# A change to a kernel

A Trainium2 kernel in raw Bass. Each change is traced through the code before it is run; then its result is given, and at the end why.

## The inputs

From the reference program:

~~~python
kernel_name = 'mk_seq_preln_d1_jaxref_r8_21dd88'
~~~

The reference program's inputs, by name, type and shape:

~~~text
L0_attn_h_t: float32 [8, 1024, 128]
L0_attn_W_DQ: float32 [128, 32]
L0_attn_b_DQ: float32 [32]
L0_attn_W_UQ: float32 [32, 1024]
L0_attn_b_UQ: float32 [1024]
L0_attn_W_DKV: float32 [128, 32]
L0_attn_b_DKV: float32 [32]
L0_attn_W_UK: float32 [32, 1024]
L0_attn_b_UK: float32 [1024]
L0_attn_W_UV: float32 [32, 1024]
L0_attn_b_UV: float32 [1024]
L0_attn_W_QR: float32 [32, 256]
L0_attn_b_QR: float32 [256]
L0_attn_W_KR: float32 [128, 32]
L0_attn_b_KR: float32 [32]
L0_attn_W_O: float32 [1024, 128]
L0_attn_b_O: float32 [128]
L0_ffn_w_gate: float32 [352, 128]
L0_ffn_w_up: float32 [352, 128]
L0_ffn_w_down: float32 [128, 352]
~~~

## The kernel

This version passes the check below. Parts that the changes do not touch are left out, as marked.

~~~python
from contextlib import ExitStack
import concourse.bass as bass
from concourse import mybir
F32 = mybir.dt.float32
F32R = mybir.dt.float32r
BF16 = mybir.dt.bfloat16
F16 = mybir.dt.float16
U32 = mybir.dt.uint32
ALU = mybir.AluOpType
ACT = mybir.ActivationFunctionType
AX = mybir.AxisListType
P = 128
LN_EPS = 1e-5
FP4_BLOCK = 16
FP4_MAX = 6.0
FP4_MIN_SCALE = 1e-12
EXPONENT_BITS = 0x7F800000
ROUND_HALF = 1.5 * 2.0 ** 22
TIES_DOWN = 1.0 - 2.0 ** -24
class Chain:
    def __init__(self, sem, per_pass):
        self.sem, self.per_pass = sem, per_pass
    def begin(self, eng, index):
        self.eng, self.base, self.n = eng, index * self.per_pass, 0
    def resume(self, eng, index, n):
        self.eng, self.base, self.n = eng, index * self.per_pass, n
    def mark(self, ins):
        self.n += 1
        ins.then_inc(self.sem, 1)
    def wait(self):
        if self.n:
            self.eng.wait_ge(self.sem, self.base + self.n)
    def link(self, ins):
        self.mark(ins)
        self.wait()
    def end(self):
        assert self.n == self.per_pass, (self.n, self.per_pass)
def mla_fp4_ffn_kernel(nc, x, W_DQ, b_DQ, W_UQ, b_UQ, W_DKV, b_DKV, W_UK, b_UK, W_UV, b_UV,
                       W_QR, b_QR, W_KR, b_KR, W_O, b_O, w_gate, w_up, w_down, out):
    B, S, D = x.shape
    DC = W_DQ.shape[1]
    DR = W_KR.shape[1]
    H = W_QR.shape[1] // DR
    DK = W_UQ.shape[1] // H
    I = w_gate.shape[0]
    LAT = DC + DR
    NT = S // P
    HALF = 512
    NSTEP = 2 * NT
    CW = 3 * DC + 1
    SCALE = float(DK + DR) ** -0.5
    NRING = 8
    RUSES = NSTEP // NRING
    LAG = 4
    QK = 3 * DC + 2
    IK = [(k, min(P, I - k)) for k in range(0, I, P)]
    NIK = len(IK)
    NB_H = I // FP4_BLOCK
    NX2 = 4
    PLEAD = NSTEP + 7
    NQ = 4
    assert 2 * LAT == P and D == P and DK == P and NT * P == S and H == NT
    with ExitStack() as ctx:
        def sb(name, shape, dt=F32):
            return ctx.enter_context(nc.sbuf_tensor(name, shape, dt))
        def bank(name):
            return ctx.enter_context(nc.psum_tensor(name, [P, HALF], F32))
        def sem(name):
            return ctx.enter_context(nc.semaphore(name))
        scores_ps = [bank(f"scores_ps{i}") for i in range(2)]
        rowmax_ps = [bank(f"rowmax_ps{i}") for i in range(2)]
        values_ps = [bank(f"values_ps{i}") for i in range(2)]
        miscA, miscB = bank("miscA"), bank("miscB")
        misc = [miscA, miscB]
        q_bank = [miscB, miscA]
        STEADY = (miscB, miscB, miscB, values_ps[1], miscB, miscB, miscA)
        piece_bank = [miscB, values_ps[0]]
        lead_bank = rowmax_ps + values_ps
        TAIL = (rowmax_ps[0], rowmax_ps[1], scores_ps[0], miscB, miscA, scores_ps[1], values_ps[0])
        ident = sb("ident", [P, P])
# ... lines 81 to 128 left out
        shift_lo = sb("shift_lo", [NT, P], F32R)
        prob = sb("prob", [P, NRING, HALF])
        prob_lo = sb("prob_lo", [P, NRING, HALF], F16)
        prob_hi = prob[:, :, :].bitcast(BF16).rearrange("p r (n two) -> p r n two", two=2)[:, :, :, 1]
        ctx_sum = sb("ctx_sum", [P, 2, 4, DC])
        row_sum_inv = sb("row_sum_inv", [P, 2, 4])
# ... lines 135 to 154 left out
        down_w_loaded, up_w_loaded, ffn_w_loaded = sem("down_w_loaded"), sem("up_w_loaded"), sem("ffn_w_loaded")
        res_loaded = [sem(f"res_loaded{i}") for i in range(2)]
        out_stored = [sem(f"out_stored{i}") for i in range(2)]
        consts_ready, ident_zeroed = sem("consts_ready"), sem("ident_zeroed")
        setup_pe, setup_act, absorb_ready = sem("setup_pe"), sem("setup_act"), sem("absorb_ready")
        chain_s = Chain(sem("chain_s"), 9 * (2 * NIK + 1))
        var_ready, rstd_ready = sem("var_ready"), sem("rstd_ready")
        minus_mean_ready, xn_ready = sem("minus_mean_ready"), sem("xn_ready")
        xn_transposed, xn_t_ready = sem("xn_transposed"), sem("xn_t_ready")
        k_projected, k_hi_ready, k_lo_ready = sem("k_projected"), sem("k_hi_ready"), sem("k_lo_ready")
        cq_projected, cq_hi_ready, cq_ready = sem("cq_projected"), sem("cq_hi_ready"), sem("cq_ready")
        c_projected, c_ready = sem("c_projected"), sem("c_ready")
        chain_ln, chain_c = Chain(sem("chain_ln"), 4), Chain(sem("chain_c"), 4)
        q_projected, q_hi_ready = sem("q_projected"), sem("q_hi_ready")
        q_rest, q_lo_ready = sem("q_rest"), sem("q_lo_ready")
        probe_ready, probe_reduced = sem("probe_ready"), sem("probe_reduced")
        max_ready, max_transposed = sem("max_ready"), sem("max_transposed")
        shift_ready, shift_loaded = sem("shift_ready"), sem("shift_loaded")
        scores_ready, prob_ready, prob_lo_ready = sem("scores_ready"), sem("prob_ready"), sem("prob_lo_ready")
        prob_used = [sem(f"prob_used{i}") for i in range(NRING)]
        values_used = [sem(f"values_used{i}") for i in range(2)]
        chain_h = Chain(sem("chain_h"), 2)
        ctx_transposed, ctx_t_ready = sem("ctx_transposed"), sem("ctx_t_ready")
        attn_out, x2_ready = sem("attn_out"), sem("x2_ready")
        var2_ready, rstd2_ready = sem("var2_ready"), sem("rstd2_ready")
        xq_ready, xq_transposed, xq_t_ready = sem("xq_ready"), sem("xq_transposed"), sem("xq_t_ready")
        gate_up, tanh_ready, gated_ready = sem("gate_up"), sem("tanh_ready"), sem("gated_ready")
        hidden_ready, hq_ready = sem("hidden_ready"), sem("hq_ready")
        hq_transposed, hq_t_ready = sem("hq_transposed"), sem("hq_t_ready")
        down, y_ready = sem("down"), sem("y_ready")
        chain_x, chain_h2 = Chain(sem("chain_x"), 11), Chain(sem("chain_h2"), 8)
        N_DOWN_W, N_UP_W, N_FFN_W = 10, 10, 5
        W_TURNED = 3 * DC + 2
        def cols(half):
            return slice(half * HALF, (half + 1) * HALF)
        class Quantizer:
            def __init__(self, chain, temps, src, dst):
                rows, n = src.shape
                self.chain, self.src, self.dst = chain, self.blocks(src), self.blocks(dst)
                self.max, self.scale, self.inv = (t[:rows, :n // FP4_BLOCK] for t in temps[:3])
                self.a, self.b = (t[:rows, :n] for t in temps[3:])
            def blocks(self, t):
                return t.rearrange("p (n k) -> p n k", k=FP4_BLOCK)
            def spread(self, t):
                return t.unsqueeze(2).to_broadcast([t.shape[0], t.shape[1], FP4_BLOCK])
            def largest(self):
                self.chain.wait()
                self.chain.mark(nc.vector.tensor_reduce(self.max, self.src, AX.X, ALU.max, apply_absolute_value=True))
            def scales(self):
                self.chain.wait()
                self.chain.mark(nc.vector.tensor_scalar(self.scale, self.max, 1.0 / FP4_MAX, FP4_MIN_SCALE, ALU.mult, ALU.max))
            def invert(self):
                self.chain.wait()
                self.chain.mark(nc.vector.reciprocal(self.inv, self.scale))
            def divide(self):
                self.chain.wait()
                self.chain.mark(nc.vector.tensor_tensor(self.blocks(self.a), self.src, self.spread(self.inv), ALU.mult))
            def exponents(self):
                self.chain.wait()
                self.chain.mark(nc.vector.tensor_scalar(self.b.bitcast(U32), self.a.bitcast(U32), EXPONENT_BITS, None,
                                                        ALU.bitwise_and))
            def steps(self):
                self.chain.wait()
                self.chain.mark(nc.vector.tensor_scalar(self.b, self.b, 1.0, ROUND_HALF, ALU.max, ALU.mult))
            def add(self):
                self.chain.wait()
                self.chain.mark(nc.vector.scalar_tensor_tensor(out=self.a, in0=self.a, scalar=TIES_DOWN, in1=self.b,
                                                               op0=ALU.mult, op1=ALU.add))
            def subtract(self):
                self.chain.wait()
                self.chain.mark(nc.vector.tensor_tensor(self.a, self.a, self.b, ALU.subtract))
            def store(self):
                self.chain.wait()
                return nc.vector.tensor_tensor(self.dst, self.blocks(self.a), self.spread(self.scale), ALU.mult)
        def tile_of(b, h, stage):
            back = stage - 1
            bb, j = (b - 1, h - back) if h >= back else (b - 2, h - back + NT)
            return bb, j, b * H + h - NT - back
        def in_stage(b, h, stage):
            return not isinstance(b, int) or b * H + h - NT - (stage - 1) >= 0
        def all_batches(eng, batch):
            batch(0, 0)
            batch(1, 1)
            with eng.Fori(1, B // 2 - 1) as p:
                batch(2 * p, 0)
                batch(2 * p + 1, 1)
            batch(B - 2, 0)
            batch(B - 1, 1)
        block = ctx.enter_context(nc.Block())
        @block.sync
        def _(sp):
            def row(v):
                return v.rearrange("(a n) -> a n", a=1)
            def column(v):
                return v.rearrange("(p a) -> p a", a=1)
            def again(w, times):
                return w.unsqueeze(0).to_broadcast([times] + list(w.shape))
            loads = []
            def load(signal, dst, src):
                sp.dma_start(dst, src).then_inc(signal, 16)
                loads.append(signal)
# ... lines 256 to 282 left out
            def load_x(b):
                sp.wait_ge(xn_ready, 2 * b)
                sp.dma_start(x_in[:, :, :], x[bass.ds(b, 1), :, :].rearrange("a (j p) d -> p (a j) d", p=P))\
                  .then_inc(x_loaded, 16)
            def load_shift(n, h):
                for k, part in enumerate((shift_hi, shift_lo)):
                    sp.wait_ge(shift_ready, 2 * n + k + 1)
                    sp.dma_start(q_lo[h % NQ][LAT + k:LAT + k + 1, :].bitcast(F32).rearrange("a (j s) -> a j s", s=P),
                                 part[:, :].bitcast(F32)).then_inc(shift_loaded, 16)
            def load_residual(b, j, i):
                sp.dma_start(x_res[:, j % 2, :], x[bass.ds(b, 1), j * P:(j + 1) * P, :].rearrange("a p d -> (a p) d"))\
                  .then_inc(res_loaded[j % 2], 16)
            def store(b, j, i):
                sp.wait_ge(y_ready, i + 1)
                sp.dma_start(out[bass.ds(b, 1), j * P:(j + 1) * P, :].rearrange("a p d -> (a p) d"), y[:, j % 2, :])\
                  .then_inc(out_stored[j % 2], 16)
            def batch(b, par):
                last = isinstance(b, int) and b == B - 1
                for h in range(H):
                    if in_stage(b, h, 1):
                        load_residual(*tile_of(b, h, 1))
                    if h == 3 and not (isinstance(b, int) and b + 2 >= B):
                        load_x(b + 2)
                    if not (last and h == H - 1):
                        load_shift(b * H + h + 1, (h + 1) % H)
                    if in_stage(b, h, 3):
                        store(*tile_of(b, h, 3))
# ... lines 310 to 322 left out
        @block.gpsimd
        def _(pool):
            pool.memset(ident[:, :], 0.0).then_inc(ident_zeroed, 1)
            pool.wait_ge(ident_zeroed, 1)
            pool.affine_select(out=ident[:, :], in_=ident[:, :], compare_op=ALU.not_equal, fill=1.0, base=0,
                               pattern=[[-1, P]], channel_multiplier=1).then_inc(consts_ready, 1)
            def inverse_std(b):
                pool.wait_ge(var_ready, b + 1)
                pool.tensor_tensor(rstd[:, :], var_eps[:, :], minus_half[:, :], ALU.pow).then_inc(rstd_ready, 1)
            def inverse_std2(i):
                pool.wait_ge(var2_ready, i + 1)
                pool.tensor_tensor(rstd2[:, :], var_eps2[:, :], minus_half[:, 0:1], ALU.pow).then_inc(rstd2_ready, 1)
            def batch(b, par):
                last = isinstance(b, int) and b == B - 1
                for h in range(H):
                    n = b * H + h
                    for u in range(NSTEP):
                        r = u % NRING
                        pool.wait_ge(prob_ready, NSTEP * n + u + 1)
                        pool.tensor_tensor(prob_lo[:, r, :], prob[:, r, :], prob_hi[:, r, :], ALU.subtract)\
                            .then_inc(prob_lo_ready, 1)
                        if u == 6 and in_stage(b, h, 1):
                            inverse_std2(n - NT)
                        if u == 10 and h == 0 and not last:
                            inverse_std(b + 1)
            pool.wait_ge(consts_ready, 11)
            inverse_std(0)
            all_batches(pool, batch)
            for j in range(NT):
                inverse_std2((B - 1) * NT + j)
        @block.scalar
        def _(act):
            W3 = 3 * DC
            def normalize_x(b, j):
                if j == 0:
                    act.wait_ge(minus_mean_ready, b + 1)
                ins = nc.scalar.activation(xn[:, j, :], x_in[:, j, :], ACT.Identity, bias=minus_mean[:, j:j + 1],
                                           scale=rstd[:, j:j + 1])
                if j % (NT // 2) == NT // 2 - 1:
                    ins.then_inc(xn_ready, 1)
            def copy_xn_t(b, half, src):
                act.wait_ge(xn_transposed, 2 * b + half + 1)
                nc.scalar.copy(xn_t[:, cols(half)], src[:, :]).then_inc(xn_t_ready, 1)
            def keys_high(b, par, half, src):
                act.wait_ge(k_projected, 2 * b + half + 1)
                for rows, dst in ((slice(LAT, P), k_hi2), (slice(0, LAT), keys[par]), (slice(0, LAT), keys_one[par])):
                    nc.scalar.activation(dst[rows, cols(half)], src[rows, :], ACT.Identity,
                                         bias=bias_k[rows, 0:1]).then_inc(k_hi_ready, 1)
            def cq_high(b, par, half, src):
                act.wait_ge(cq_projected, 2 * b + half + 1)
                nc.scalar.activation(cq[par][0:W3, cols(half)], src[0:W3, :], ACT.Identity,
                                     bias=bias_q[:, 0:1]).then_inc(cq_hi_ready, 1)
            def q_high(n, h, half):
                act.wait_ge(q_projected, 2 * n + half + 1)
                nc.scalar.copy(q_hi[h % NQ][:, cols(half)], q_bank[half][:, :]).then_inc(q_hi_ready, 1)
            def q_low(n, h, half):
                act.wait_ge(q_rest, 2 * n + half + 1)
                nc.scalar.copy(q_lo[h % NQ][0:LAT, cols(half)], q_bank[half][0:LAT, :]).then_inc(q_lo_ready, 1)
            def copy_context_t(i, src):
                act.wait_ge(ctx_transposed, i + 1)
                nc.scalar.copy(context_t[:, :], src[:, 0:H * DC]).then_inc(ctx_t_ready, 1)
            def copy_xq_t(i, src):
                act.wait_ge(xq_transposed, i + 1)
                nc.scalar.copy(xq_t[:, :], src[:, 0:P]).then_inc(xq_t_ready, 1)
            def tanh(i, src):
                act.wait_ge(gate_up, 2 * i + 1)
                nc.scalar.activation(tanh_g[:, :], src[:, 0:I], ACT.Tanh, scale=0.5).then_inc(tanh_ready, 1)
            def copy_hq_t(i, src):
                act.wait_ge(hq_transposed, i + 1)
                full, m = (NIK - 1) * P, IK[-1][1]
                nc.scalar.copy(hq_t[:, 0:full], src[:, 0:full]).then_inc(hq_t_ready, 1)
                nc.scalar.copy(hq_t[0:m, full:full + P], src[0:m, full:full + P]).then_inc(hq_t_ready, 1)
            def copy_ffn_weights(g):
                act.wait_ge(setup_pe, 6 + g)
                if g < 2:
                    nc.scalar.copy(wgu_t[:, g, :], miscB[:, 0:I]).then_inc(setup_act, 1)
                else:
                    for t, (k, m) in enumerate(IK):
                        ins = nc.scalar.copy(wdown_t[0:m, t, :], miscB[0:m, t * P:(t + 1) * P])
                    ins.then_inc(setup_act, 1)
            def batch(b, par):
                last = isinstance(b, int) and b == B - 1
                for h in range(H):
                    n = b * H + h
                    i = n - NT
                    nxt = 1 - par
                    for u in range(NSTEP):
                        r = u % NRING
                        act.wait_ge(scores_ready, NSTEP * n + u + 1)
                        act.wait_ge(prob_used[r], RUSES * n + u // NRING + 1)
                        nc.scalar.activation(prob[:, r, :], scores_ps[u % 2][:, :], ACT.Exp).then_inc(prob_ready, 1)
                        if not (last and h + 2 >= H):
                            if u in (0, 2):
# ... lines 416 to 418 left out
                        if u == 0 and not last:
                            if h == 4:
                                keys_high(b + 1, nxt, 1, piece_bank[1])
                            if h == 5:
                                cq_high(b + 1, nxt, 1, piece_bank[1])
                        if u == 2 and in_stage(b, h, 1):
                            copy_context_t(i, STEADY[0])
                        if u == 6 and in_stage(b, h, 2):
                            tanh(i - 1, STEADY[3])
                        if u in (4, 6, 8) and isinstance(b, int) and b == 0 and h == H - 1:
                            copy_ffn_weights(u // 2 - 2)
                        if u in (7, 8, 9, 10) and h in (1, 2) and not last:
# ... lines 431 to 433 left out
                        if u == 12 and not last:
                            if h in (1, 2):
                                copy_xn_t(b + 1, h - 1, piece_bank[0])
                            if h == 3:
                                keys_high(b + 1, nxt, 0, piece_bank[0])
                            if h == 4:
                                cq_high(b + 1, nxt, 0, piece_bank[0])
                        if u == 15 and in_stage(b, h, 1):
                            copy_xq_t(i, STEADY[2])
# ... lines 443 to 496 left out
        def _(dve):
            for half in range(2):
                nc.vector.memset(row_sum_inv[:, half, :], 1.0).then_inc(values_used[half], 1)
            for r in range(NRING):
                nc.vector.memset(prob_lo[:, r, 0:1], 0.0).then_inc(prob_used[r], 1)
            nc.vector.memset(ones_row[:, :], 1.0).then_inc(consts_ready, 1)
            nc.vector.memset(minus_half[:, :], -0.5).then_inc(consts_ready, 1)
# ... lines 504 to 507 left out
            def row_statistics(b, half):
                chain_ln.begin(dve, b)
                chain_ln.n = half
                if half == 0:
                    dve.wait_ge(x_loaded, 16 * (b + 1))
                for j in range(half * NT // 2, (half + 1) * NT // 2):
                    ins = nc.vector.bn_stats(stats[:, j, :], x_in[:, j, :])
                chain_ln.mark(ins)
            def statistics(b):
# ... lines 517 to 520 left out
                nc.vector.tensor_tensor(total, stats[:, :, 1], stats[:, :, 4], ALU.add)
                nc.vector.tensor_tensor(diff, stats[:, :, 1], stats[:, :, 4], ALU.subtract)
                chain_ln.link(nc.vector.tensor_tensor(squares, stats[:, :, 2], stats[:, :, 5], ALU.add))
                nc.vector.tensor_scalar(mean[:, :], total, 0.5, None, ALU.mult)
# ... lines 525 to 529 left out
            def minus_mean_scaled(b):
                dve.wait_ge(rstd_ready, b + 1)
                nc.vector.scalar_tensor_tensor(out=minus_mean[:, :], in0=mean[:, :], scalar=-1.0, in1=rstd[:, :],
                                               op0=ALU.mult, op1=ALU.mult).then_inc(minus_mean_ready, 1)
            def keys_low(b, par, half, src):
                dve.wait_ge(k_hi_ready, 6 * b + 3 * half + 1)
                nc.vector.scalar_tensor_tensor(out=keys[par][LAT:P, cols(half)], in0=src[LAT:P, :],
                                               scalar=bias_k[LAT:P, 0:1], in1=k_hi2[LAT:P, cols(half)],
                                               op0=ALU.add, op1=ALU.subtract).then_inc(k_lo_ready, 1)
            def cq_low(b, par, half, src):
                dve.wait_ge(cq_hi_ready, 2 * b + half + 1)
                rows = slice(DC, 2 * DC)
                nc.vector.scalar_tensor_tensor(out=cq[par][rows, cols(half)], in0=src[rows, :],
                                               scalar=bias_q[rows, 0:1], in1=cq[par][rows, cols(half)],
                                               op0=ALU.add, op1=ALU.subtract).then_inc(cq_ready, 1)
            def split_values(b, par, src):
                chain_c.begin(dve, b)
                dve.wait_ge(c_projected, b + 1)
                cp = src[:, 0:NT * DC].rearrange("p (j d) -> p j d", d=DC)
                chain_c.link(nc.vector.tensor_tensor(c_full[:, :, :], cp, bias_c[:, :].unsqueeze(1).to_broadcast([P, NT, DC]),
                                                     ALU.add))
                hi, mid, lo = (cval[par][:, :, (2 - k) * DC:(3 - k) * DC] for k in range(3))
                chain_c.link(nc.vector.tensor_copy(hi, c_full[:, :, :]))
                chain_c.link(nc.vector.tensor_tensor(c_rest[:, :, :], c_full[:, :, :], hi, ALU.subtract))
                chain_c.link(nc.vector.tensor_copy(mid, c_rest[:, :, :]))
                nc.vector.tensor_tensor(lo, c_rest[:, :, :], mid, ALU.subtract).then_inc(c_ready, 1)
                chain_c.end()
            def probe_max(n, h, k, src):
                dve.wait_ge(probe_ready, NSTEP * n + k + 1)
                nc.vector.tensor_reduce(tile_max[:, h % 2, k // 2, k % 2:k % 2 + 1], src[:, :], AX.X, ALU.max)\
                    .then_inc(probe_reduced, 1)
            def max_of_rows(n, h):
                dve.wait_ge(probe_reduced, NSTEP * (n + 1))
                nc.vector.tensor_reduce(row_max[:, :], tile_max[:, h % 2, :, :], AX.X, ALU.max).then_inc(max_ready, 1)
            def shift_high(n):
                dve.wait_ge(max_transposed, n + 1)
                nc.vector.tensor_scalar(shift_hi[:, :], miscA[0:NT, 0:P], -1.0, None, ALU.mult).then_inc(shift_ready, 1)
            def shift_low(n):
                dve.wait_ge(shift_ready, 2 * n + 1)
                nc.vector.scalar_tensor_tensor(out=shift_lo[:, :], in0=miscA[0:NT, 0:P], scalar=-1.0, in1=shift_hi[:, :],
                                               op0=ALU.mult, op1=ALU.subtract).then_inc(shift_ready, 1)
            def normalize(n, h, par, half):
                chain_h.begin(dve, n)
                chain_h.n = half
                dve.wait_ge(prob_used[NRING - 1], RUSES * n + (half + 1) * RUSES // 2 + 1)
                acc = values_ps[half][:, 0:4 * CW].rearrange("p (s c) -> p s c", c=CW)
                nc.vector.tensor_reduce(ctx_sum[:, half, :, :], acc[:, :, 0:3 * DC].rearrange("p s (k d) -> p s d k", k=3),
                                        AX.X, ALU.add)
                chain_h.link(nc.vector.reciprocal(row_sum_inv[:, half, :], acc[:, :, 3 * DC]))
                nc.vector.tensor_tensor(context[par][:, 4 * half:4 * half + 4, h * DC:(h + 1) * DC], ctx_sum[:, half, :, :],
                                        row_sum_inv[:, half, :].unsqueeze(2).to_broadcast([P, 4, DC]),
                                        ALU.mult).then_inc(values_used[half], 1)
            def residual(b, j, i, src):
                dve.wait_ge(attn_out, i + 1)
                dve.wait_ge(res_loaded[j % 2], 16 * (b * (NT // 2) + j // 2 + 1))
                nc.vector.tensor_tensor(x2[:, j % NX2, :], src[:, 0:D], x_res[:, j % 2, :], ALU.add).then_inc(x2_ready, 1)
            def statistics2(j, i):
                chain_x.begin(dve, i)
                dve.wait_ge(x2_ready, i + 1)
                chain_x.mark(nc.vector.bn_stats(stats2[:, :], x2[:, j % NX2, :]))
            def aggregate2():
                chain_x.mark(nc.vector.bn_aggr(mean_var2[:, :], stats2[:, :]))
            def variance2(i):
                chain_x.wait()
                nc.vector.tensor_scalar(var_eps2[:, :], mean_var2[:, 1:2], LN_EPS, None, ALU.add).then_inc(var2_ready, 1)
            def normalize_x2(j, i):
                dve.wait_ge(rstd2_ready, i + 1)
                chain_x.mark(nc.vector.tensor_scalar(x2n[:, :], x2[:, j % NX2, :], mean_var2[:, 0:1], rstd2[:, 0:1],
                                                     ALU.subtract, ALU.mult))
            def gate(i, gate_ps):
                dve.wait_ge(tanh_ready, i + 1)
                nc.vector.scalar_tensor_tensor(out=gated[:, :], in0=tanh_g[:, :], scalar=1.0,
                                               in1=gate_ps[:, 0:I], op0=ALU.add, op1=ALU.mult).then_inc(gated_ready, 1)
            def up(i, up_ps):
                dve.wait_ge(gate_up, 2 * (i + 1))
                dve.wait_ge(gated_ready, i + 1)
                nc.vector.scalar_tensor_tensor(out=hidden[:, :], in0=gated[:, :], scalar=0.5, in1=up_ps[:, 0:I],
                                               op0=ALU.mult, op1=ALU.mult).then_inc(hidden_ready, 1)
            def largest_hidden(i):
                chain_h2.begin(dve, i)
                dve.wait_ge(hidden_ready, i + 1)
                hquant.largest()
            def add_out(b, j, i, src):
                dve.wait_ge(down, i + 1)
                dve.wait_ge(out_stored[j % 2], 16 * (b * (NT // 2) + j // 2 + 1))
                nc.vector.tensor_tensor(y[:, j % 2, :], src[:, 0:D], x2[:, j % NX2, :], ALU.add).then_inc(y_ready, 1)
            xquant = Quantizer(chain_x, quant_x, x2n[:, :], xq[:, :])
            hquant = Quantizer(chain_h2, quant_h, hidden[:, :], hq[:, :])
            def weight_quantizer(t):
                if t == 2 * NIK:
                    return Quantizer(chain_s, quant_h, wdown_raw[:, :], wq_down[:, :])
                rows = IK[t % NIK][1]
                return Quantizer(chain_s, quant_h, wraw[0:rows, t, :], wq_x[0:rows, t, :])
            def batch(b, par):
                last = isinstance(b, int) and b == B - 1
                for h in range(H):
                    n = b * H + h
                    i = n - NT
                    nxt = 1 - par
                    s1, s2, s3 = (in_stage(b, h, k) for k in (1, 2, 3))
                    def probe_step(u):
                        ahead, k = (u + PLEAD) // NSTEP, (u + PLEAD) % NSTEP
                        if not (last and h + ahead >= H):
                            probe_max(n + ahead, h + ahead, k, rowmax_ps[k % 2])
                    weights = isinstance(b, int) and b == 0 and h < 2 * NIK + 1
                    if weights:
                        wquant = weight_quantizer(h)
                        if h == 0:
                            dve.wait_ge(ffn_w_loaded, 16 * N_FFN_W)
                            chain_s.begin(dve, 0)
                    probe_step(0)
                    if h == 1 and not last:
                        minus_mean_scaled(b + 1)
                    if s3:
                        chain_h2.resume(dve, i - 2, 3)
                        hquant.divide()
                    probe_step(1)
                    if s3:
                        hquant.exponents()
                    if h == 0 and not last:
# ... lines 650 to 655 left out
                    if not last:
                        if h == 4:
                            keys_low(b + 1, nxt, 1, piece_bank[1])
                        if h == 5:
                            cq_low(b + 1, nxt, 1, piece_bank[1])
                    probe_step(3)
                    if s3:
                        hquant.subtract()
                    probe_step(4)
                    if not (isinstance(b, int) and b == 0 and h == 0):
                        normalize(n - 1, (h - 1) % H, par if h > 0 else nxt, 1)
                    probe_step(5)
                    if weights:
# ... lines 669 to 728 left out
                    if weights:
                        wquant.subtract()
                    if s1:
                        xquant.steps()
                    if s1:
                        xquant.add()
                    if s1:
                        xquant.subtract()
                    probe_step(13)
                    if weights:
# ... lines 739 to 742 left out
                    if not last:
                        if h == 3:
                            keys_low(b + 1, nxt, 0, piece_bank[0])
                        if h == 4:
                            cq_low(b + 1, nxt, 0, piece_bank[0])
                        if h == 5:
                            split_values(b + 1, nxt, piece_bank[0])
                    normalize(n, h, par, 0)
                    probe_step(14)
# ... lines 752 to 789 left out
            def front(k):
                residual(B - 1, k, (B - 1) * NT + k, TAIL[1])
                statistics2(k, (B - 1) * NT + k)
                chain_x.wait()
# ... lines 794 to 797 left out
            for k in range(NT + 2):
# ... lines 799 to 813 left out
                if s1:
                    xquant.divide()
                hquant.subtract()
                if s1:
                    xquant.exponents()
# ... lines 819 to 828 left out
                if s1:
                    xquant.subtract()
                if s2:
                    largest_hidden(i - 1)
# ... lines 833 to 847 left out
        def _(pe):
            mm = nc.tensor.matmul
            tr = nc.tensor.transpose
            def transpose_xn(b, half, dst):
                pe.wait_ge(xn_ready, 2 * b + half + 1)
                for j in range(NT // 2):
                    last = tr(dst[:, j * P:(j + 1) * P], xn[:, half * NT // 2 + j, :], ident[:, :])
                last.then_inc(xn_transposed, 1)
            def project_keys(b, half, dst):
                pe.wait_ge(xn_t_ready, 2 * b + half + 1)
                mm(dst[:, :], wd[:, :], xn_t[:, cols(half)], start=True, stop=True).then_inc(k_projected, 1)
            def keys_read(b, half):
                pe.wait_ge(k_hi_ready, 6 * b + 3 * half + 3)
                pe.wait_ge(k_lo_ready, 2 * b + half + 1)
            def project_cq(b, half, dst):
                mm(dst[0:3 * DC, :], wdq[:, :], xn_t[:, cols(half)], start=True, stop=True).then_inc(cq_projected, 1)
            def cq_read(b, half):
                pe.wait_ge(cq_hi_ready, 2 * b + half + 1)
                pe.wait_ge(cq_ready, 2 * b + half + 1)
            def project_values(b, dst):
                for j in range(NT):
                    last = mm(dst[:, j * DC:(j + 1) * DC], xn_t[:, j * P:(j + 1) * P], wd[:, 0:DC], start=True, stop=True)
                last.then_inc(c_projected, 1)
            def q_read(n, half):
                pe.wait_ge(q_hi_ready, 2 * n + half + 1)
                pe.wait_ge(q_lo_ready, 2 * n + half + 1)
            def project_q(h, half, par):
                mm(q_bank[half][:, :], absorb[:, h, :, :].rearrange("p r n -> p (r n)"), cq[par][:, cols(half)],
                   start=True, stop=True).then_inc(q_projected, 1)
            def subtract_high(n, h, half):
                pe.wait_ge(q_hi_ready, 2 * n + half + 1)
                mm(q_bank[half][:, :], minus_ident[:, :], q_hi[h % NQ][:, cols(half)], start=False, stop=True,
                   skip_group_check=True).then_inc(q_rest, 1)
            def probe(n, h, k, par):
                if k == 0:
                    pe.wait_ge(q_hi_ready, 2 * (n + 1))
                    pe.wait_ge(q_lo_ready, 2 * (n + 1))
                pe.wait_ge(probe_reduced, NSTEP * n + k - 1)
                probe_product(h, k, par, rowmax_ps[k % 2])
            def probe_product(h, k, par, dst):
                j, half = k // 2, k % 2
                mm(dst[:, :], q_hi[h % NQ][:, j * P:(j + 1) * P], keys[par][:, cols(half)],
                   start=True, stop=True).then_inc(probe_ready, 1)
            def turn_max(n):
                pe.wait_ge(max_ready, n + 1)
                tr(miscA[0:NT, 0:P], row_max[:, :], ident[:, :]).then_inc(max_transposed, 1)
            def score(n, h, u, par):
                half, t = u // NT, u % NT
                if u == 0:
                    pe.wait_ge(shift_loaded, 32 * (n + 1))
                    pe.wait_ge(q_lo_ready, 2 * (n + 1))
                if not (isinstance(n, int) and n == 0 and u < 2):
                    pe.wait_ge(prob_ready, NSTEP * n + u - 1)
                to = scores_ps[u % 2]
                mm(to[:, :], keys[par][:, t * P:(t + 1) * P], q_hi[h % NQ][:, cols(half)], start=True, stop=False)
                mm(to[:, :], keys_one[par][:, t * P:(t + 1) * P], q_lo[h % NQ][:, cols(half)], start=False, stop=True)\
                    .then_inc(scores_ready, 1)
            def values(n, v, par):
                half, t, r = v // NT, v % NT, v % NRING
                if t == 0:
                    pe.wait_ge(values_used[half], n + 1)
                pe.wait_ge(prob_ready, NSTEP * n + v + 1)
                pe.wait_ge(prob_lo_ready, NSTEP * n + v + 1)
                for s in range(4):
                    blk = slice(s * P, (s + 1) * P)
                    mm(values_ps[half][:, s * CW:(s + 1) * CW], prob_hi[:, r, blk], cval[par][:, t, 0:CW],
                       start=(t == 0 and s == 0), stop=False, skip_group_check=True)
                    last = mm(values_ps[half][:, s * CW + DC:(s + 1) * CW], prob_lo[:, r, blk], cval[par][:, t, DC:CW],
                              start=False, stop=(t == NT - 1), skip_group_check=True)
                last.then_inc(prob_used[r], 1)
            def turn_context(b, j, par, dst):
                pe.wait_ge(values_used[j // 4], (b + 1) * H + 1)
                for k in range(2):
                    last = tr(dst[:, k * P:(k + 1) * P], context[par][:, j, k * P:(k + 1) * P], ident[:, :])
                last.then_inc(ctx_transposed, 1)
            def attention_out(i, dst, k):
                if k == 0:
                    pe.wait_ge(ctx_t_ready, i + 1)
                mm(dst[:, 0:D], context_t[:, k * P:(k + 1) * P], wvo[:, k, :], start=(k == 0), stop=False)
                if k == 0:
                    return
                mm(dst[:, 0:D], ones_row[:, :], bias_row[:, :], start=False, stop=True).then_inc(attn_out, 1)
            def turn_xq(i, dst):
                pe.wait_ge(xq_ready, i + 1)
                tr(dst[:, 0:P], xq[:, :], ident[:, :]).then_inc(xq_transposed, 1)
            def gate_product(i, gate_dst):
                pe.wait_ge(xq_t_ready, i + 1)
                mm(gate_dst[:, 0:I], xq_t[:, :], wgu_t[:, 0, :], start=True, stop=True).then_inc(gate_up, 1)
            def up_product(i, up_dst):
                mm(up_dst[:, 0:I], xq_t[:, :], wgu_t[:, 1, :], start=True, stop=True).then_inc(gate_up, 1)
            def turn_hq(i, dst):
                pe.wait_ge(hq_ready, i + 1)
                for t, (k, m) in enumerate(IK):
                    last = tr(dst[0:m, t * P:(t + 1) * P], hq[:, k:k + m], ident[:, :])
                last.then_inc(hq_transposed, 1)
            def down_out(i, dst):
                pe.wait_ge(hq_t_ready, 2 * (i + 1))
                for t, (k, m) in enumerate(IK):
                    last = mm(dst[:, 0:D], hq_t[0:m, t * P:(t + 1) * P], wdown_t[0:m, t, :],
                              start=(t == 0), stop=(t == NIK - 1))
                last.then_inc(down, 1)
            def turn_ffn_weights(g):
                if g == 0:
                    pe.wait_ge(chain_s.sem, chain_s.per_pass)
                else:
                    pe.wait_ge(setup_act, 7 + g)
                for t, (k, m) in enumerate(IK):
                    if g < 2:
                        last = tr(miscB[:, k:k + m], wq_x[0:m, g * NIK + t, :], ident[0:m, 0:m])
                    else:
                        last = tr(miscB[0:m, t * P:(t + 1) * P], wq_down[:, k:k + m], ident[:, :])
                last.then_inc(setup_pe, 1)
            def batch(b, par):
                last = isinstance(b, int) and b == B - 1
                for h in range(H):
                    n = b * H + h
                    i = n - NT
                    nxt = 1 - par
                    s1, s2, s3 = (in_stage(b, h, k) for k in (1, 2, 3))
                    for u in range(NSTEP):
                        score(n, h, u, par)
                        ahead, k = (u + PLEAD) // NSTEP, (u + PLEAD) % NSTEP
                        if not (last and h + ahead >= H):
                            probe(n + ahead, (h + ahead) % H, k, par if h + ahead < H else nxt)
                        if not (last and h + 2 >= H):
                            if u == 0:
                                if in_stage(b, h - 1, 1):
                                    pe.wait_ge(xq_t_ready, i)
                                project_q((h + 2) % H, 0, par if h + 2 < H else nxt)
                        if u == 0 and not last and h in (4, 5):
                            pe.wait_ge(values_used[0], n + 1)
                            (project_keys if h == 4 else project_cq)(b + 1, 1, piece_bank[1])
                        if u == 2:
                            if in_stage(b, h, 4):
                                pe.wait_ge(y_ready, i - 2)
                            if not (last and h + 2 >= H):
                                project_q((h + 2) % H, 1, par if h + 2 < H else nxt)
                                pe.wait_ge(q_lo_ready, 2 * (n + 2) + 1)
                            elif s1:
                                pe.wait_ge(xq_t_ready, i)
                            if s1:
                                turn_context(b - 1, h, nxt, STEADY[0])
                        if u in (4, 6, 8) and isinstance(b, int) and b == 0 and h == H - 1:
                            turn_ffn_weights(u // 2 - 2)
                        if u == 4 and not last:
# ... lines 993 to 1012 left out
                        if u == 12:
                            if isinstance(b, int) and b == 0 and h == H - 1:
                                pe.wait_ge(setup_act, 10)
                            if s3:
# ... lines 1017 to 1034 left out
                                pe.wait_ge(shift_ready, 2 * (n + 2))
                            if s3:
                                down_out(i - 2, STEADY[6])
                        if u == 15:
                            if not last:
                                if h in (1, 2):
                                    pe.wait_ge(xn_t_ready, 2 * (b + 1) + h)
                                if h == 3:
                                    keys_read(b + 1, 0)
                                if h == 4:
                                    cq_read(b + 1, 0)
                                if h == 5:
                                    pe.wait_ge(c_ready, b + 2)
                            if s1:
                                turn_xq(i, STEADY[2])
                        if u % 2:
                            for v in (u - LAG - 1, u - LAG):
                                if v >= 0:
                                    values(n, v, par)
                                elif not (isinstance(b, int) and b == 0 and h == 0):
                                    values(n - 1, NSTEP + v, par if h > 0 else nxt)
                        if u in (1, 3) and not (last and h + 2 >= H):
                            subtract_high(n + 2, h + 2, u // 2)
            pe.wait_ge(consts_ready, 11)
            for half in range(2):
                transpose_xn(0, half, misc[half])
            pe.wait_ge(down_w_loaded, 16 * N_DOWN_W)
            for half in range(2):
                project_keys(0, half, misc[half])
            pe.wait_ge(up_w_loaded, 16 * N_UP_W)
            W = DC + 1
            for h in range(H):
                hc = slice(h * DK, (h + 1) * DK)
                dst, at = scores_ps[h // 4], h % 4 * W_TURNED
                tr(dst[:, at:at + W], wuq[:, hc], ident[0:W, 0:W])
                tr(dst[:, at + W:at + W + DC], wuk[:, hc], ident[0:DC, 0:DC])
                last = tr(dst[:, at + W + DC:at + 2 * W + DC], wuv[:, hc], ident[0:W, 0:W])
                if h % 4 == 3:
                    last.then_inc(setup_pe, 1)
# ... lines 1074 to 1077 left out
            for h in range(H):
                last = mm(rowmax_ps[0][0:QK, h * DC:(h + 1) * DC], head_t[:, h, 0:QK], head_t[:, h, QK:QK + DC],
                          start=True, stop=True)
            last.then_inc(setup_pe, 1)
            for h in range(H):
                last = mm(values_ps[h // 4][0:DC, h % 4 * P:(h % 4 + 1) * P], head_t[:, h, QK + DC:QK + 2 * DC], wo[:, h, :],
                          start=True, stop=True)
            last.then_inc(setup_pe, 1)
            project_values(0, scores_ps[0])
# ... lines 1087 to 1091 left out
            for r in range(2):
                pe.wait_ge(out_stored[r], 16)
            mm(rowmax_ps[1][:, D:D + DC], ones_row[:, :], bdkv_row[:, :], start=True, stop=True)
            for h in range(H):
                mm(rowmax_ps[1][0:1, 0:D], head_t[:, h, QK + 2 * DC:QK + 2 * DC + 1], wo[:, h, :], start=(h == 0), stop=False)
            mm(rowmax_ps[1][0:1, 0:D], ones_row[:, 0:1], bo_row[:, :], start=False, stop=True).then_inc(setup_pe, 1)
            for half in range(2):
                subtract_high(0, 0, half)
            for half in range(2):
                q_read(0, half)
                project_q(1, half, 0)
            for half in range(2):
                subtract_high(1, 1, half)
            pe.wait_ge(setup_act, 7)
            for k in range(PLEAD):
                if k >= 4:
                    pe.wait_ge(probe_reduced, k - 3)
                probe_product(k // NSTEP, k % NSTEP, 0, lead_bank[k % 4])
                if k == NSTEP + 2:
                    q_read(1, 1)
                    turn_max(0)
            q_read(1, 0)
            pe.wait_ge(c_ready, 1)
            all_batches(pe, batch)
            for u in range(LAG):
                values(B * H - 1, NSTEP - LAG + u, 1)
            pe.wait_ge(values_used[0], B * H + 1)
            turn_context(B - 1, 0, 1, TAIL[0])
            for k in range(2):
                attention_out((B - 1) * NT, TAIL[1], k)
            for k in range(NT + 2):
                i = (B - 1) * NT + k
                pe.wait_ge(y_ready, i - 2)
                if k < NT + 1:
                    pe.wait_ge(hidden_ready, i - 1)
                    gate_product(i - 1, TAIL[3])
                    up_product(i - 1, TAIL[4])
                if k + 1 < NT:
                    turn_context(B - 1, k + 1, 1, TAIL[0])
                    pe.wait_ge(x2_ready, i + 1)
                    for part in range(2):
                        attention_out(i + 1, TAIL[1], part)
                turn_hq(i - 2, TAIL[5])
                if k < NT:
                    turn_xq(i, TAIL[2])
                down_out(i - 2, TAIL[6])
_INS = ['h_t', 'W_DQ', 'b_DQ', 'W_UQ', 'b_UQ', 'W_DKV', 'b_DKV', 'W_UK', 'b_UK', 'W_UV', 'b_UV', 'W_QR', 'b_QR',
        'W_KR', 'b_KR', 'W_O', 'b_O']
_INS = [f'L0_attn_{n}' for n in _INS] + ['L0_ffn_w_gate', 'L0_ffn_w_up', 'L0_ffn_w_down']
_OUTS = [((8, 1024, 128), 'float32')]
def kernel(**inputs):
# ... lines 1143 to 1145 left out
    from concourse.bass_utils import run_bass_kernel_spmd as _run
    nc = _bacc.Bacc("TRN2", target_bir_lowering=False, num_devices=1)
    arrays, args = {}, []
    for name in _INS:
        a = _np.ascontiguousarray(inputs[name])
        arrays[f"in_{name}_dram"] = a
        args.append(nc.dram_tensor(f"in_{name}_dram", a.shape, _mybir.dt.from_np(a.dtype), kind="ExternalInput").ap())
    for i, (shape, dtype) in enumerate(_OUTS):
        dt = _mybir.dt.from_np(_np.dtype(dtype))
        args.append(nc.dram_tensor(f"out_{i}_dram", shape, dt, kind="ExternalOutput").ap())
    mla_fp4_ffn_kernel(nc, *args)
    r = _run(nc, [arrays], core_ids=[0])
    got = tuple(r.results[0][f"out_{i}_dram"] for i in range(len(_OUTS)))
    return got[0]
~~~

## The check

Each version is built for the chip and then run in the instruction-level simulator with its race detector on. The run must end, and the outputs must be finite and agree with the reference within bounds. A version can fail by a data race, a semaphore race, a deadlock, NaN or inf, wrong values, a read of memory that it has not written, or a refusal by the build. The simulator fills memory that was never written with NaN and refuses most reads of bytes that still belong to an earlier tile.

## Change 1, to the kernel above

~~~diff
--- before.py
+++ after.py
@@ -59,6 +59,7 @@
     NX2 = 4
     PLEAD = NSTEP + 7
     NQ = 4
+    TILES, TILES_FIRST_BATCH, TILES_LAST_HEAD = (5,), (3, 7, 11), tuple(range(1, NSTEP - 2, 2))
     assert 2 * LAT == P and D == P and DK == P and NT * P == S and H == NT
     with ExitStack() as ctx:
         def sb(name, shape, dt=F32):
@@ -170,7 +171,8 @@
         probe_ready, probe_reduced = sem("probe_ready"), sem("probe_reduced")
         max_ready, max_transposed = sem("max_ready"), sem("max_transposed")
         shift_ready, shift_loaded = sem("shift_ready"), sem("shift_loaded")
-        scores_ready, prob_ready, prob_lo_ready = sem("scores_ready"), sem("prob_ready"), sem("prob_lo_ready")
+        scores_ready, prob_ready = sem("scores_ready"), sem("prob_ready")
+        prob_lo_gpsimd, prob_lo_vector = sem("prob_lo_gpsimd"), sem("prob_lo_vector")
         prob_used = [sem(f"prob_used{i}") for i in range(NRING)]
         values_used = [sem(f"values_used{i}") for i in range(2)]
         chain_h = Chain(sem("chain_h"), 2)
@@ -230,6 +232,17 @@
             back = stage - 1
             bb, j = (b - 1, h - back) if h >= back else (b - 2, h - back + NT)
             return bb, j, b * H + h - NT - back
+        def vector_tiles(b, h):
+            if isinstance(b, int) and b == 0:
+                return TILES_FIRST_BATCH
+            if isinstance(b, int) and b == B - 1 and h == H - 1:
+                return TILES_LAST_HEAD
+            return TILES
+        def tiles_before(b, h, vector):
+            first, other = ((len(t) if vector else NSTEP - len(t)) for t in (TILES_FIRST_BATCH, TILES))
+            if isinstance(b, int) and b == 0:
+                return h * first
+            return other * H * b + (other * h + H * (first - other))
         def in_stage(b, h, stage):
             return not isinstance(b, int) or b * H + h - NT - (stage - 1) >= 0
         def all_batches(eng, batch):
@@ -338,9 +351,10 @@
                     n = b * H + h
                     for u in range(NSTEP):
                         r = u % NRING
-                        pool.wait_ge(prob_ready, NSTEP * n + u + 1)
-                        pool.tensor_tensor(prob_lo[:, r, :], prob[:, r, :], prob_hi[:, r, :], ALU.subtract)\
-                            .then_inc(prob_lo_ready, 1)
+                        if u not in vector_tiles(b, h):
+                            pool.wait_ge(prob_ready, NSTEP * n + u + 1)
+                            pool.tensor_tensor(prob_lo[:, r, :], prob[:, r, :], prob_hi[:, r, :], ALU.subtract)\
+                                .then_inc(prob_lo_gpsimd, 1)
                         if u == 6 and in_stage(b, h, 1):
                             inverse_std2(n - NT)
                         if u == 10 and h == 0 and not last:
@@ -558,6 +572,10 @@
                 dve.wait_ge(probe_ready, NSTEP * n + k + 1)
                 nc.vector.tensor_reduce(tile_max[:, h % 2, k // 2, k % 2:k % 2 + 1], src[:, :], AX.X, ALU.max)\
                     .then_inc(probe_reduced, 1)
+            def probabilities_low(n, u):
+                dve.wait_ge(prob_ready, NSTEP * n + u + 1)
+                r = u % NRING
+                nc.vector.tensor_tensor(prob_lo[:, r, :], prob[:, r, :], prob_hi[:, r, :], ALU.subtract).then_inc(prob_lo_vector, 1)
             def max_of_rows(n, h):
                 dve.wait_ge(probe_reduced, NSTEP * (n + 1))
                 nc.vector.tensor_reduce(row_max[:, :], tile_max[:, h % 2, :, :], AX.X, ALU.max).then_inc(max_ready, 1)
@@ -628,6 +646,8 @@
                     nxt = 1 - par
                     s1, s2, s3 = (in_stage(b, h, k) for k in (1, 2, 3))
                     def probe_step(u):
+                        if u - 3 in vector_tiles(b, h):
+                            probabilities_low(n, u - 3)
                         ahead, k = (u + PLEAD) // NSTEP, (u + PLEAD) % NSTEP
                         if not (last and h + ahead >= H):
                             probe_max(n + ahead, h + ahead, k, rowmax_ps[k % 2])
@@ -902,12 +922,18 @@
                 mm(to[:, :], keys[par][:, t * P:(t + 1) * P], q_hi[h % NQ][:, cols(half)], start=True, stop=False)
                 mm(to[:, :], keys_one[par][:, t * P:(t + 1) * P], q_lo[h % NQ][:, cols(half)], start=False, stop=True)\
                     .then_inc(scores_ready, 1)
-            def values(n, v, par):
+            def values(b, h, v, par):
+                n = b * H + h
+                tiles = vector_tiles(b, h)
                 half, t, r = v // NT, v % NT, v % NRING
                 if t == 0:
                     pe.wait_ge(values_used[half], n + 1)
                 pe.wait_ge(prob_ready, NSTEP * n + v + 1)
-                pe.wait_ge(prob_lo_ready, NSTEP * n + v + 1)
+                vector_before = sum(t < v for t in tiles)
+                if v in tiles:
+                    pe.wait_ge(prob_lo_vector, tiles_before(b, h, True) + vector_before + 1)
+                else:
+                    pe.wait_ge(prob_lo_gpsimd, tiles_before(b, h, False) + v - vector_before + 1)
                 for s in range(4):
                     blk = slice(s * P, (s + 1) * P)
                     mm(values_ps[half][:, s * CW:(s + 1) * CW], prob_hi[:, r, blk], cval[par][:, t, 0:CW],
@@ -1050,9 +1076,9 @@
                         if u % 2:
                             for v in (u - LAG - 1, u - LAG):
                                 if v >= 0:
-                                    values(n, v, par)
+                                    values(b, h, v, par)
                                 elif not (isinstance(b, int) and b == 0 and h == 0):
-                                    values(n - 1, NSTEP + v, par if h > 0 else nxt)
+                                    values(*((b, h - 1) if h > 0 else (b - 1, H - 1)), NSTEP + v, par if h > 0 else nxt)
                         if u in (1, 3) and not (last and h + 2 >= H):
                             subtract_high(n + 2, h + 2, u // 2)
             pe.wait_ge(consts_ready, 11)
@@ -1114,7 +1140,7 @@
             pe.wait_ge(c_ready, 1)
             all_batches(pe, batch)
             for u in range(LAG):
-                values(B * H - 1, NSTEP - LAG + u, 1)
+                values(B - 1, H - 1, NSTEP - LAG + u, 1)
             pe.wait_ge(values_used[0], B * H + 1)
             turn_context(B - 1, 0, 1, TAIL[0])
             for k in range(2):
~~~

### Trace

1. Diff, in order.
   - Constants: three tile tuples are added, with `NSTEP = 16` (`H == NT == 8`).
   - Semaphores: `prob_lo_ready` becomes `prob_lo_gpsimd` and `prob_lo_vector`.
   - Helpers: `vector_tiles(b, h)` and `tiles_before(b, h, vector)` are new.
   - GpSimd: skips the `prob_lo` subtraction for tiles in `vector_tiles`.
   - Vector: new `probabilities_low(n, u)` writes `prob_lo[:, r, :]` and increments `prob_lo_vector`.
   - `probe_step(u)`: calls it for tile `u - 3`, before the probe guard.
   - TensorE: `values(b, h, v, par)` chooses one of the two semaphores; its three call sites pass a batch and a head.

2. Constants by hand. `x` has shape (8, 1024, 128) by `_OUTS`, so B = 8 and NT = 8. The first-batch tuple is (3, 7, 11), the ordinary one (5,). `tuple(range(1, NSTEP - 2, 2))` is range(1, 14, 2) = (1, 3, 5, 7, 9, 11, 13), seven tiles, used only for b = 7, h = 7.

3. Operands of the new Vector instruction. `prob` fp32, `prob_hi` a bf16 view of it, `prob_lo` fp16, all SBUF, all starting at partition 0. Both inputs start in one quadrant, so the Trainium skill's VectorE page gives no held-instruction hang from them. It is the instruction GpSimd ran, on an engine that reads and writes SBUF. Legal.

4. Does the Vector read see finished bytes? `dve.wait_ge(prob_ready, NSTEP * n + u + 1)` waits for the Exp of that very tile, whose increment rides on the activation. Could its write land on `prob_lo` still being read by an older matmul? ScalarE waits `prob_used[r] >= RUSES * n + u // NRING + 1` before that Exp, and `prob_used[r]` is raised by the last matmul that reads the slot's previous use. The chain TensorE, ScalarE, Vector covers the write. The next Exp into slot r needs `prob_used[r]` again, which TensorE raises only after waiting for the low part, so Vector's read of `prob` is over by then. Ordered.

5. Is either count ambiguous? `prob_lo_gpsimd` is raised by GpSimd alone and `prob_lo_vector` by Vector alone, each in tile order, so a threshold identifies one tile. GpSimd completion order over eight cores is by whole instructions, each posting on completion of all cores. This kind of wait is the same form as before the split.

6. `tiles_before` arithmetic. For Vector: first = 3, other = 1. Batch 0, h: 3h. Batch 1, h = 0: 8 * 1 + 0 + 8 * 2 = 24, and batch 0 gives 8 * 3 = 24. Batch 4, h = 2: 32 + 2 + 16 = 50; actual 24 + 3 * 8 + 2 = 50. For GpSimd: first = 13, other = 15. Batch 1, h = 0: 120 + 8 * (-2) = 104 = 8 * 13. Both agree. The last head's own set does not disturb a base count, since nothing follows it. Symbolic batches 2p and 2p + 1 lie in 2..5, so falling to `TILES` is right for them.

7. The carried-over call: `(b, h - 1) if h > 0 else (b - 1, H - 1)`. For b = 1, h = 0 it gives (0, 7), the first-batch set. For b = 2p, p = 1 it gives symbolic 1, where `TILES` is right. For b = 7, h = 0 it gives (6, 7), `TILES`. v is 12 to 15 there, which is in neither tuple, so GpSimd's semaphore is waited on: batch 0, h = 0, v = 12 waits 0 + 12 - 3 + 1 = 10; GpSimd's tiles 0..12 without 3, 7, 11 number 10. Agrees.

8. Ordinary head, tile 5: Vector computes it in `probe_step(8)`. TensorE needs it in `values` at u = 9 (v = 4, 5). By then `probe` for u = 8 has been issued, and its u = 9 probe waits only for the reduction two probes back, that of step 7. Vector's step 8 needs Exp of tile 5, whose scores were issued at u = 5. No cycle shows in the printed lines.

9. First batch, the tightest: tile 11 at `probe_step(14)`. `normalize(n, h, par, 0)` stands before it and waits for `prob_used[7]` from v = 7, which TensorE issues at u = 11. Tile 11 is read by `values` at u = 15. TensorE's waits at u = 15, such as `keys_read(b + 1, 0)`, rest on Vector work placed before step 14 in the printed code. The order runs forward. Tiles 3 and 7 run at steps 6 and 10 and are read at u = 7 and u = 11, with the same one-step slack. Lines between steps 5 and 13 are left out, so the other work between them cannot be checked.

10. Last head, b = 7, h = 7. `u - 3 in vector_tiles(b, h)` fires at u = 4, 6, 8, 10, 12, 14 for tiles 1, 3, 5, 7, 9, 11. Tile 13 needs u = 16. Is there a `probe_step(16)`? Steps 0, 1, 3, 4, 5, 13, 14 are printed, and others stand in left-out lines, which the diff does not alter. TensorE issues probes for `u in range(NSTEP)`, 0 to 15, one per step. A seventeenth call per head would reduce `(16 + 23) % 16 = 7`, ahead 2, the probe that u = 0 of the next head already covers, and would break the `probe_reduced` counts of sixteen per head that `max_of_rows` uses. So the passing code's calls run 0 to 15 and no step 16 exists.

11. Does another engine write tile 13 of that head? GpSimd tests `if u not in vector_tiles(b, h)`; 13 is in the tuple, so it skips. Nothing printed calls `probabilities_low` outside `probe_step`. Nobody computes it.

12. What does TensorE do? After `all_batches`, `values(B - 1, H - 1, NSTEP - LAG + u, 1)` runs v = 12, 13, 14, 15. v = 12: GpSimd threshold, tiles_before plus 12 - 6 + 1 = 7; GpSimd's even tiles 0..12 number 7, passes. v = 13: in `tiles`, `vector_before` = 6, base 8 * 7 + 7 + 16 = 79, so it waits `prob_lo_vector >= 86`. Vector's total: 24 + 48 + 7 + 6 = 85. The wait is one short and no later increment exists.

13. Consequence: TensorE stops before v = 13, so `prob_used[5]` and later `prob_used[7]` do not rise for the last tiles. The tail's `values_used` and `attn_out` never arrive, and the last output tiles are never stored. No stale read occurs, because the wait blocks it.

14. Weighing: all earlier accesses close, the riskiest being the `prob_lo` slot reuse, closed by `prob_used[r]` through `prob_ready`. The missing tile 13 is certain on every schedule, and shows as a wait for 86 that stays at 85. The forecast is a hang in the last head's final values products.

Verdict before the run: it deadlocks (chance of passing: 4 in 100).

### Result

The version deadlocked.

~~~text
DeadlockException: Deadlock detected!
simulate(): machine quiescent with 44 timeline(s) still parked — deadlock:
  core 0 I-13533: parked on SemWait { wait: SyncWait { sync_type: semaphore, id: 151, ant_name: Some("prob_used7"), wait_mode: sem_ge_imm, wait_value: Some(129), wait_reg: None }, receive_overhead_ns: 7 }
  core 0 I-2787: parked on SemWait { wait: SyncWait { sync_type: semaphore, id: 159, ant_name: Some("var2_ready"), wait_mode: sem_ge_imm, wait_value: Some(57), wait_reg: None }, receive_overhead_ns: 35 }
[cut]
~~~

## Trying a fix

Steps 10 to 12 found it: tile 13 has no producer. In the cut message, `prob_used7` at 129 is the wait of `normalize` for n = 63, half 1; `var2_ready` at 57 is `inverse_std2(56)`. Ending `TILES_LAST_HEAD` at 11 returns tile 13 to GpSimd and corrects TensorE's choice.

~~~diff
--- before.py
+++ after.py
@@ -60,5 +60,5 @@
     PLEAD = NSTEP + 7
     NQ = 4
-    TILES, TILES_FIRST_BATCH, TILES_LAST_HEAD = (5,), (3, 7, 11), tuple(range(1, NSTEP - 2, 2))
+    TILES, TILES_FIRST_BATCH, TILES_LAST_HEAD = (5,), (3, 7, 11), tuple(range(1, NSTEP - 3, 2))
     assert 2 * LAT == P and D == P and DK == P and NT * P == S and H == NT
     with ExitStack() as ctx:
~~~

The tuple becomes (1, 3, 5, 7, 9, 11), all reached by steps 4 to 14. Vector's total stays 85, and its last wait is for 85. GpSimd gains tile 13: its last-head offsets for v = 13, 14, 15 become 8, 9, 10, matching its ten tiles. Slot reuse is ordered as in ordinary heads. The remaining risk is a race or tail fault that the stop hid; it is small, since the tail code is unchanged. Chance of passing: 94 in 100.

The patched version passed the check.

The run confirms that tile 13 on GpSimd lets every wait be met; the patched version was not run on a chip. It cures the fault and adds no extra order. Vector gives up one last-head tile but keeps six; a Vector call for tile 13 after step 15 was another place. In the forecast, "its last wait is for 85" is TensorE's wait on Vector's count, for v = 11.

## Why change 1 failed

A wait for at least a count is met only when the increments, from whichever engines raise the semaphore, add up to that count; here the code's own counts show one too few. Before the change, GpSimd made each tile of each head and alone raised `prob_lo_ready`, so no tile could lack a producer. With the patch its threshold for tile 13, 929 + 13 - 6 + 1 = 937, equals its base plus eight tiles. A chip would hang too, though this was not run.

The trace in hindsight. Steps 10 to 12 decided it, and 85 against 86 recounts. Step 13 is partly false: "The tail's `values_used` and `attn_out` never arrive". `normalize` for n = 63, half 0, waits for `prob_used[7]` at 126 + 1 + 1 = 128, which v = 7 supplies, so `values_used[0]` does reach 65. What stays missing is the last increment of `values_used[1]` and the tail's `attn_out`. Step 10's absence of a call with 16 was inferred from the probe counts, with lines left out; that inference did not exclude a guarded call, and the deadlock supports it. Step 8's "waits only for the reduction two probes back" is too strong: the probe at u = 9 has `k == 0`, so it also waits for `q_hi_ready` and `q_lo_ready`, which ScalarE raises; the conclusion for tile 5 stands. Step 9's left-out work is settled for the simulator by the patched version, which keeps tiles 3, 7 and 11.

To carry over. When work is split between two engines by a tile list, check that each listed tile has a call on the engine taking it over, offset included (here tile t needs step t + 3), and compare the last wait's threshold with the total increments.
